# A change to a kernel

A Trainium2 kernel in raw Bass. Each change is traced through the code before it is run; then its result is given, and at the end why.

## The inputs

From the reference program:

~~~python
kernel_name = 'mk_gnn_resnorm_d1_gnn_r32_bc97b8'
_drawn_inputs = setup_inputs
def setup_inputs(seed: int=0):
    np.random.seed(seed)
    _w = jnp.asarray
    def _rec_inputs():
        import jax
        import jax.numpy as jnp
        _gk = jax.random.key(seed)
        x = -0.000202 + 1 * jax.random.normal(jax.random.fold_in(_gk, 1), (3125, 128), jnp.float32)
        _s = jax.random.randint(jax.random.fold_in(_gk, 2), (50000,), 0, 3125, jnp.int32)
        _d = jax.random.randint(jax.random.fold_in(_gk, 3), (50000,), 0, 3125, jnp.int32)
        _loop = jnp.arange(3125, dtype=jnp.int32)
        src = jnp.concatenate([_s, _d, _loop])
        dst = jnp.concatenate([_d, _s, _loop])
        _o = jnp.argsort(dst, stable=True)
        src = src[_o]
        dst = dst[_o]
        edge_attr_16 = -1.40915e-05 + 1.00011 * jax.random.normal(jax.random.fold_in(_gk, 12), (103125, 16), jnp.float32)
        return (x, src, dst, edge_attr_16)
    x, src, dst, edge_attr_16 = _rec_inputs()
    def _L0_gnn_setup():
        import jax, jax.numpy as jnp
        import numpy as np
        N_NODES = 50000
        N_EDGES = 20000
        HIDDEN = 128
        EDGE_FEATS = 16
        NUM_LAYERS = 4
        NUM_GRAPHS = 64
        LN_EPS = 1e-05
        key = jax.random.key(seed)
        ks = jax.random.split(key, 12)
        s = 1.0 / np.sqrt(HIDDEN)
        se = 1.0 / np.sqrt(EDGE_FEATS)
        return {'x': jax.random.normal(ks[0], (N_NODES, HIDDEN), jnp.float32), 'batch_index': jnp.sort(jax.random.randint(ks[1], (N_NODES,), 0, NUM_GRAPHS)), 'edge_index': jax.random.randint(ks[2], (2, N_EDGES), 0, N_NODES), 'edge_attr': jax.random.normal(ks[3], (N_EDGES, EDGE_FEATS), jnp.float32), 'We': jax.random.uniform(ks[4], (EDGE_FEATS, HIDDEN), jnp.float32, -se, se), 'be': jax.random.uniform(ks[5], (HIDDEN,), jnp.float32, -se, se), 'W1': jax.random.uniform(ks[6], (NUM_LAYERS, HIDDEN, HIDDEN), jnp.float32, -s, s), 'b1': jax.random.uniform(ks[7], (NUM_LAYERS, HIDDEN), jnp.float32, -s, s), 'W2': jax.random.uniform(ks[8], (NUM_LAYERS, HIDDEN, HIDDEN), jnp.float32, -s, s), 'b2': jax.random.uniform(ks[9], (NUM_LAYERS, HIDDEN), jnp.float32, -s, s), 'ln_g': jnp.ones((NUM_LAYERS, HIDDEN), jnp.float32), 'ln_b': jnp.zeros((NUM_LAYERS, HIDDEN), jnp.float32)}
    _L0_gnn_all = _L0_gnn_setup()
    _L0_gnn_in = {k: v for k, v in _L0_gnn_all.items() if k in ('We', 'be', 'W1', 'b1', 'W2', 'b2', 'ln_g', 'ln_b')}
    del _L0_gnn_all
    return {'x': x, 'src': src, 'dst': dst, 'edge_attr_16': edge_attr_16, 'L0_gnn_We': _L0_gnn_in['We'], 'L0_gnn_be': _L0_gnn_in['be'], 'L0_gnn_W1': _L0_gnn_in['W1'], 'L0_gnn_b1': _L0_gnn_in['b1'], 'L0_gnn_W2': _L0_gnn_in['W2'], 'L0_gnn_b2': _L0_gnn_in['b2'], 'L0_gnn_ln_g': _L0_gnn_in['ln_g'], 'L0_gnn_ln_b': _L0_gnn_in['ln_b']}
def setup_inputs(seed=0):
    import zlib
    import numpy as np
    out = dict(_drawn_inputs(seed))
    spreads = {'L0_gnn_ln_g': (1.0, 0.2), 'L0_gnn_ln_b': (0.0, 0.1)}
    factors = {'L0_gnn_b1': 8.0, 'L0_gnn_b2': 8.0}
    for name, (base, spread) in spreads.items():
        noise = np.random.default_rng([zlib.crc32(name.encode()), seed]).standard_normal(out[name].shape)
        drawn = base * np.exp(spread * noise) if base else spread * noise
        out[name] = jnp.asarray(drawn.astype(out[name].dtype))
    for name, factor in factors.items():
        out[name] = (out[name] * factor).astype(out[name].dtype)
    return out
~~~

## The kernel

This version passes the check below. Parts that the changes do not touch are left out, as marked.

~~~python
import concourse.bass as bass
from concourse import mybir
from contextlib import ExitStack
F32 = mybir.dt.float32
BF16 = mybir.dt.bfloat16
FP8 = mybir.dt.float8e4
U8 = mybir.dt.uint8
I32 = mybir.dt.int32
ALU = mybir.AluOpType
ACT = mybir.ActivationFunctionType
AX = mybir.AxisListType
NODES, HID = 3125, 128
EDGES, FEATS = 103125, 16
LAYERS = 4
EPS = 1e-5
P = 128
NB = 125
BLOCKS = NODES // NB
BPG = 5
GROUPS = BLOCKS // BPG
GN = NB * BPG
GF = BPG * HID
GA, GB = 3 * NB, 2 * NB
EPP = 29
CE = P * EPP
CHUNKS = -(-EDGES // CE)
TAIL0 = EDGES - CE
OVERLAP = (CHUNKS - 1) * CE - TAIL0
DIRECT = 6
SORTED = EPP - DIRECT
SPARE = 1
FILLED = BLOCKS + SPARE
FETCHED = SPARE + DIRECT
TILES = FILLED + DIRECT
SLOTS = P * TILES
SORT_SLOTS = P * FILLED
ROWS = SORT_SLOTS + P * SORTED
REC = 20
TB = 4
BATCHES = -(-TILES // TB)
ACT_BATCHES = BLOCKS // TB
RING = 4
FIRST_PART = 17
AHEAD = 2
WIN = 128
ZW = NODES + WIN
WINDOWS = -(-NODES // WIN)
PAIRS = CHUNKS // 2
STACK = 6 * FEATS
NO_BLOCK, NOWHERE = 31.0, -1.0e6
# ... lines 51 to 53 left out
    def __init__(self, eng, sem):
        self.eng, self.sem, self.base, self.n = eng, sem, 0, 0
    def at(self, base):
        self.base, self.n = base, 0
    def __call__(self, ins):
        self.n += 1
        ins.then_inc(self.sem, 1)
        self.eng.wait_ge(self.sem, self.base + self.n)
def gnn_kernel(nc, x, src, dst, attr, we, be, w1, b1, w2, b2, ln_g, ln_b, out):
    ctx = ExitStack()
    with ctx:
        def sb(name, shape, dt=F32):
            return ctx.enter_context(nc.sbuf_tensor(name, shape, dt))
        def sem(name):
            return ctx.enter_context(nc.semaphore(name))
        table = nc.dram_tensor("table", (NODES, HID), F32, kind="Internal").ap()
        records = nc.dram_tensor("records", (CHUNKS * ROWS, REC), F32, kind="Internal").ap()
        stacks = nc.dram_tensor("stacks", (CHUNKS, STACK, SLOTS), BF16, kind="Internal").ap()
        picks = nc.dram_tensor("picks", (CHUNKS, NB, BLOCKS * P), U8, kind="Internal").ap()
# ... lines 73 to 75 left out
        before = sb("before", [P, P], BF16)
# ... lines 77 to 103 left out
        zeros = sb("zeros", [P, FILLED * REC])
        EC = CHUNKS * EPP
        src_i = sb("src_i", [P, EC], I32)
        dst_i = sb("dst_i", [P, EC], I32)
        block_all = sb("block_f", [P, EC + SORTED])
        block_f = block_all[:, 0:EC]
        dst_f = sb("dst_f", [P, EC])
        tmp_a = sb("tmp_a", [P, EC])
        tmp_b = sb("tmp_b", [P, EC])
        tmp_i = sb("tmp_i", [P, EC], I32)
        base_i = tmp_i[:, :].rearrange("p (k t) -> p k t", t=EPP)
        meta = sb("meta", [P, EC, 4])
# ... lines 116 to 145 left out
        pick_now = [sb(f"pick_now{n}", [NB, BLOCKS * P], FP8) for n in range(2)]
        spare_now = [sb(f"spare_now{n}", [P, FETCHED], I32) for n in range(2)]
        gath = [sb(f"gath{n}", [P, FETCHED * HID]) for n in range(2)]
        msg = [sb(f"msg{n}", [P, TB * HID]) for n in range(RING)]
# ... lines 150 to 154 left out
        z_cols = sb("z_cols", [P, ZW])
        after_ranks = meta[:, :, :].rearrange("p e w -> p (e w)")
        rest = [after_ranks[0:NB, n * GF:(n + 1) * GF] for n in range(2)]
        hid = after_ranks[:, 2 * GF:2 * GF + GN]
        zn = [tmp_a[0:NB, 0:GF], tmp_b[0:NB, 0:GF]]
        stats = sb("stats", [NB, BPG, 6])
        mv = [sb(f"mv{n}", [NB, BPG, 2]) for n in range(2)]
        std = [sb(f"std{n}", [NB, BPG]) for n in range(2)]
        rstd = [sb(f"rstd{n}", [NB, BPG]) for n in range(2)]
        shift = [sb(f"shift{n}", [NB, BPG]) for n in range(2)]
        g_attr = rec[0][:, :, :].rearrange("p t w -> p (t w)")[:, 0:EPP * FEATS]
        g_src = sb("g_src", [P, 1], I32)
        g_dst = sb("g_dst", [P, 1])
        g_feat = sb("g_feat", [P, FEATS])
        g_cols = sb("g_cols", [FEATS, P])
        g_rows = gath[0][:, 0:HID]
        g_msg = msg[0][:, 0:HID]
        g_hot = hot[0][:, 0, :]
        psum = ctx.enter_context(nc.psum_tensor("psum", [P, 8 * 512], F32))
        bank = lambda n, m=1: psum[:, n * 512:(n + m) * 512]
        p_hid, p_z2, p_tr = bank(0, 2), [bank(2, 2), bank(4, 2)], bank(6, 2)
        p_win = [bank(4), bank(5)]
        p_before = [bank(6), bank(7)]
        s_const = sem("consts_made")
        s_zero = sem("zeros_made")
        s_ends = sem("ends_loaded")
        s_x = sem("x_loaded")
        s_we = sem("we_loaded")
        s_par = sem("params_loaded")
        s_cleared = sem("records_cleared")
        s_prep = sem("prep_steps")
        s_prep_pe = sem("prep_products")
        s_masked = sem("overlap_masked")
        s_attr = [sem(f"attr_loaded{n}") for n in range(2)]
        s_rank = sem("rank_steps")
        s_tot = sem("totals_ready")
        s_pre = sem("totals_before")
        s_row = sem("rows_ready")
        s_scat = [sem(f"records_scattered{n}") for n in range(2)]
        s_slot = sem("slots_loaded")
        s_slotfree = sem("slots_used")
        s_unp = sem("unpack_steps")
        s_stackrows = sem("stack_rows_ready")
        s_local = sem("locals_ready")
        s_bc = sem("locals_spread")
# ... lines 200 to 252 left out
        table_view = table.rearrange("(c b p) f -> c p b f", p=NB, b=BPG)
        rec_view = records.rearrange("(k r) w -> k r w", r=ROWS)
        def blocks(ap):
            return ap.rearrange("p (b f) -> p b f", b=BPG)
        def apart(eng):
            eng.sem_inc(s_apart, 1)
        def flat_free(a):
            return a[:, :, :].rearrange("p b t -> p (b t)")
        def flat(a):
            return a.rearrange("(o n) -> o n", o=1)
        def attr_of(k):
            if isinstance(k, int) and k == CHUNKS - 1:
                a = attr[TAIL0:EDGES, :]
            else:
                a = attr[bass.ds(k * CE, CE), :]
            return a.rearrange("(p t) f -> p t f", t=EPP)
        blk = ctx.enter_context(nc.Block())
        @blk.sync
        def _(sp):
            for rows, e in ((dst_i, dst), (src_i, src)):
                last = (CHUNKS - 1) * EPP
                sp.dma_start(rows[:, 0:last].rearrange("p (k t) -> p k t", t=EPP),
                             e[0:(CHUNKS - 1) * CE].rearrange("(k p t) -> p k t", p=P, t=EPP)).then_inc(s_ends, 16)
                sp.dma_start(rows[:, last:EC], e[TAIL0:EDGES].rearrange("(p t) -> p t", t=EPP)).then_inc(s_ends, 16)
            for n in range(2):
                sp.dma_start(rec[n][:, :, 0:FEATS], attr_of(n)).then_inc(s_attr[n], 16)
            for c in range(GROUPS):
                sp.dma_start(blocks(x_rows[:, c, :]), x_view[c]).then_inc(s_x, 16)
            sp.dma_start(be_all[:, :], flat(be).to_broadcast((NB, HID))).then_inc(s_x, 16)
            sp.dma_start(we_f[:, :], we).then_inc(s_we, 16)
            for n in range(STACK // FEATS):
                sp.dma_start(we_rows[n * FEATS:(n + 1) * FEATS, 0, :], we).then_inc(s_we, 16)
            sp.wait_ge(s_zero, 1)
            sp.dma_start(rec_view[:, 0:SORT_SLOTS, :].rearrange("k (p j) w -> p k (j w)", p=P),
                         zeros[:, :].unsqueeze(1).to_broadcast((P, CHUNKS, FILLED * REC))).then_inc(s_cleared, 16)
            sp.dma_start(w12[:, :].rearrange("p (l n) -> p l n", l=LAYERS)[:, :, 0:HID], w1.rearrange("l k n -> k l n")).then_inc(s_par, 16)
            sp.dma_start(w12[:, :].rearrange("p (l n) -> p l n", l=LAYERS)[:, :, HID:2 * HID], w2.rearrange("l k n -> k l n")).then_inc(s_par, 16)
            with nc.allow_non_contiguous_dma(reason="512 biases, once"):
                sp.dma_start(b1_cols[:, :], b1.rearrange("l n -> n l")).then_inc(s_par, 16)
            sp.dma_start(b2_rows[:, :], b2.rearrange("(o l) n -> o (l n)", o=1).to_broadcast((3, LAYERS * HID))).then_inc(s_par, 16)
            for rows, par in ((g_all, ln_g), (b_all, ln_b)):
                sp.dma_start(rows[:, :], par.rearrange("(o l) n -> o (l n)", o=1).to_broadcast((NB, LAYERS * HID))).then_inc(s_par, 16)
            def store_table(first):
                for c in range(GROUPS):
                    sp.wait_ge(s_tab, first + c + 1)
                    sp.dma_start(table_view[c], blocks(tab_rows[:, c, :])).then_inc(s_table, 16)
            store_table(0)
            def read_slots(k, s, use):
                sp.wait_ge(s_slotfree, k + 1)
                sp.wait_ge(s_attr[s], use * 16)
                sp.wait_ge(s_row, k + 1)
                sp.dma_start(slots[:, FILLED:TILES, :], rec[s][:, SORTED:EPP, :]).then_inc(s_slot, 16)
                sp.wait_ge(s_scat[s], use * (16 * SORTED))
                sp.dma_start(slots[:, 0:FILLED, :].rearrange("p j w -> p (j w)"),
                             rec_view[bass.ds(k, 1), 0:SORT_SLOTS, :].rearrange("o (p j) w -> p (o j w)", p=P)).then_inc(s_slot, 16)
            with sp.Fori(0, PAIRS - 2) as i:
                for s in range(2):
# ... lines 310 to 321 left out
            def load_chunk(l, k, s):
                sp.wait_ge(s_sum, ((l + 1) * CHUNKS + k - 1) * BATCHES)
                sp.dma_start(stack_now[s][:, :], stacks[bass.ds(k, 1)].rearrange("o a b -> (o a) b")).then_inc(s_str[s], 16)
                sp.dma_start(pick_now[s][:, :].bitcast(U8), picks[bass.ds(k, 1)].rearrange("o a b -> (o a) b")).then_inc(s_str[s], 16)
# ... lines 326 to 346 left out
        def _(pool):
            G = nc.gpsimd
            G.memset(zeros[:, :], 0.0).then_inc(s_zero, 1)
            G.iota(iota_i[:, :], pattern=[[1, P]], base=0, channel_multiplier=0)
            G.iota(part_i[:, :], pattern=[[0, 1]], base=0, channel_multiplier=1)
            G.iota(base_i, pattern=[[ROWS, CHUNKS], [0, EPP]], base=0, channel_multiplier=0)
            G.iota(lost_i[:, :], pattern=[[P, SORTED]], base=0, channel_multiplier=1)
            G.memset(ident[:, :], 0.0)
            G.memset(ones[:, :], 1.0).then_inc(s_const, 1)
            pool.wait_ge(s_const, 1)
            G.affine_select(out=ident[:, :], in_=ident[:, :], compare_op=ALU.not_equal, fill=1.0,
                            base=0, pattern=[[-1, P]], channel_multiplier=1)
            G.affine_select(out=before_f[:, :], in_=ones[:, :], compare_op=ALU.is_gt, fill=0.0,
                            base=0, pattern=[[1, P]], channel_multiplier=-1).then_inc(s_const, 1)
            last = slice((CHUNKS - 1) * EPP, EC)
            def mask(ap, fill):
                return G.affine_select(out=ap, in_=ap, compare_op=ALU.is_ge, fill=fill,
                                       base=-OVERLAP, pattern=[[1, EPP]], channel_multiplier=EPP)
            pool.wait_ge(s_masked, 1)
            mask(meta[:, last, 1], 0.0)
            mask(dst_f[:, last], NOWHERE).then_inc(s_masked, 1)
            pool.wait_ge(s_masked, 3)
            mask(block_f[:, last], NO_BLOCK).then_inc(s_masked, 1)
            pool.wait_ge(s_cleared, 16)
            def scatter_records(s, tiles):
                for t in tiles:
                    G.indirect_dma_start(out=records, out_offset=bass.IndirectOffsetOnAxis(ap=row_i[s][:, t:t + 1], axis=0),
                                         in_=rec[s][:, t, :], in_offset=None).then_inc(s_scat[s], 16)
            def records_there(k, s, use):
                pool.wait_ge(s_attr[s], use * 16)
                pool.wait_ge(s_row, k + 1)
                apart(pool)
            def scatter_and_gather(k, s, use, use_before):
                records_there(k, s, use)
                scatter_records(s, range(0, FIRST_PART))
                pool.wait_ge(s_table, 16 * GROUPS)
                gather_spare(1 - s, use_before)
                scatter_records(s, range(FIRST_PART, SORTED))
            def gather_spare(s, use):
                pool.wait_ge(s_staged[s], use)
                apart(pool)
                for t in range(FETCHED):
                    G.indirect_dma_start(out=gath[s][:, t * HID:(t + 1) * HID], out_offset=None, in_=table,
                                         in_offset=bass.IndirectOffsetOnAxis(ap=spare_now[s][:, t:t + 1], axis=0),
                                         ).then_inc(s_gath[s], 16)
            records_there(0, 0, 1)
            scatter_records(0, range(SORTED))
            with pool.Fori(0, PAIRS - 1) as i:
                scatter_and_gather(i * 2 + 1, 1, i + 1, i + 1)
                scatter_and_gather(i * 2 + 2, 0, i + 2, i + 1)
            scatter_and_gather(CHUNKS - 1, 1, PAIRS, PAIRS)
            gather_spare(1, PAIRS)
            pool.wait_ge(s_flag, 1)
            flag = pool.value_load(flag_i[0:1, 0:1])
            with pool.Fori(0, LAYERS) as l:
                with pool.If(0 < flag):
                    with pool.Fori(0, EC) as n:
                        pool.wait_ge(s_gtile, l * EC + n + 1)
                        apart(pool)
                        G.indirect_dma_start(out=g_rows, out_offset=None, in_=table,
                                             in_offset=bass.IndirectOffsetOnAxis(ap=g_src[:, 0:1], axis=0)).then_inc(s_ggath, 16)
                n = (l + 1) * GROUPS
                for c in range(GROUPS + 2):
                    if c < GROUPS:
                        pool.wait_ge(s_h, n + c - GROUPS + 1)
                        G.tensor_tensor(out=tab_rows[:, c, :], in0=h_rows[:, c, :], in1=be_wide[:, :], op=ALU.add).then_inc(s_tab, 1)
                    if 1 <= c <= GROUPS:
                        cols = slice((c - 1) * GF, c * GF)
                        pool.wait_ge(s_parts, n + max(c - 2, 0))
                        pool.wait_ge(s_part1, n - GROUPS + c)
                        G.tensor_tensor(out=rest[c % 2][:, :], in0=tab_rows[:, c - 1, :], in1=parts[:, 0, cols], op=ALU.subtract).then_inc(s_rest, 1)
                    if c >= 2:
                        cols = slice((c - 2) * GF, (c - 1) * GF)
                        pool.wait_ge(s_part2, n - GROUPS + c - 1)
                        G.tensor_tensor(out=parts[:, 2, cols], in0=rest[(c - 1) % 2][:, :], in1=parts[:, 1, cols], op=ALU.subtract).then_inc(s_parts, 1)
                with pool.If(l < LAYERS - 1):
                    pool.wait_ge(s_table, (l + 2) * (16 * GROUPS))
                    apart(pool)
                    with pool.Fori(0, PAIRS) as i:
                        for s in range(2):
                            gather_spare(s, (l + 1) * PAIRS + i + 1)
        def start_sums(act, c, count):
            act.wait_ge(s_htr, count)
            nc.scalar.copy(z_cols[:, c * GN:(c + 1) * GN].rearrange("p (b n) -> p b n", b=BPG),
                           blocks(p_tr[:, 0:GF])[:, :, 0:NB]).then_inc(s_zc, 1)
        @blk.scalar
        def _(act):
            S = nc.scalar
            for c in range(GROUPS):
                start_sums(act, c, c + 1)
            def relu_batches(c, last_step):
                for b in range(ACT_BATCHES):
                    act.wait_ge(s_sc, c * BATCHES + b + 1)
                    act.wait_ge(s_sum, c * BATCHES + b + 1)
                    S.activation(msg[b % RING][:, :], bank(b % RING), ACT.Relu).then_inc(s_act, 1)
                    if b == 1:
                        last_step()
            def save_chunk(k, s):
                for b in range(4):
                    act.wait_ge(s_strp, k * 4 + b + 1)
                    lo, hi = b * 8, min(b * 8 + 8, TILES)
                    S.copy(stack_now[s][:, lo * P:hi * P], bank(2 + b % 2).bitcast(BF16)[0:STACK, 0:(hi - lo) * P]).then_inc(s_stc, 1)
                act.wait_ge(s_stc, (k + 1) * 4)
                act.dma_start(stacks[bass.ds(k, 1)].rearrange("o a b -> (o a) b"), stack_now[s][:, :]).then_inc(s_saved, 16)
                act.wait_ge(s_pick, (k + 1) * 7)
                act.dma_start(picks[bass.ds(k, 1)].rearrange("o a b -> (o a) b"), pick_now[s][:, :].bitcast(U8)).then_inc(s_saved, 16)
# ... lines 453 to 461 left out
            def stage(k, s):
                S.copy(spare_now[s][:, :], spare_src[:, bass.ds(k * FETCHED, FETCHED)]).then_inc(s_staged[s], 1)
            def deviation(c, count):
                act.wait_ge(s_var, count)
                S.activation(std[c % 2][:, :], mv[c % 2][:, :, 1], ACT.Sqrt, bias=eps[:, 0:1]).then_inc(s_std, 1)
            def normalize(c, count, z, to):
                act.wait_ge(s_scale, count)
                for b in range(BPG):
                    row = slice(b * HID, (b + 1) * HID)
                    last = S.activation(to[:, row], z[:, row], ACT.Identity, bias=shift[c % 2][:, b:b + 1], scale=rstd[c % 2][:, b:b + 1])
                last.then_inc(s_norm, 1)
            stage(0, 0)
            with act.Fori(0, LAYERS) as l:
# ... lines 475 to 477 left out
                def hidden_relu(c):
                    act.wait_ge(s_hidp, n + c + 1)
                    if c:
                        act.wait_ge(s_z2p, n + c)
                    apart(act)
                    bias = b1_cols[:, bass.ds(l, 1)]
                    S.activation(hid[:, 0:GA], p_hid[:, 0:GA], ACT.Relu, bias=bias)
                    S.activation(hid[:, GA:GN], p_hid[:, 512:512 + GB], ACT.Relu, bias=bias).then_inc(s_hid, 1)
# ... lines 486 to 508 left out
                            def next_rows():
                                act.wait_ge(s_left, c * 2 + 1)
                                apart(act)
                                stage(k + 1, 1 - s)
# ... lines 513 to 518 left out
        def _(dve):
            V = nc.vector
            TT = V.tensor_tensor
# ... lines 522 to 526 left out
            V.memset(most[:, :], 0.0)
            V.memset(block_all[:, EC:], NO_BLOCK)
            dve.sem_inc(s_slotfree, 1)
            dve.sem_inc(s_savefree, 2)
            dve.sem_inc(s_left, 1)
            dve.sem_inc(s_added, 2)
            dve.sem_inc(s_gfree, 1)
            dve.sem_inc(s_gz, 1)
            dve.wait_ge(s_const, 2)
            V.tensor_copy(iota_f[:, :], iota_i[:, :])
            V.tensor_copy(part_f[:, :], part_i[:, :])
            V.tensor_copy(base_f[:, :], tmp_i[:, :])
            V.tensor_copy(ident_b[:, :], ident[:, :])
            V.tensor_copy(lost_f[:, :], lost_i[:, :])
            prep(V.tensor_copy(before[:, :], before_f[:, :]))
            dve.wait_ge(s_ends, 64)
            prep(V.tensor_copy(dst_f[:, :], dst_i[:, :]))
            by_chunk = lambda a: a.rearrange("p (k t) -> p k t", t=EPP)
            V.tensor_reduce(ends[:, 0, :], by_chunk(dst_f[:, :]), axis=AX.X, op=ALU.min)
            prep(V.tensor_reduce(ends[:, 1, :], by_chunk(dst_f[:, :]), axis=AX.X, op=ALU.max))
            dve.wait_ge(s_prep_pe, 1)
            V.tensor_reduce(span[:, 0:1], bank(0)[0:CHUNKS, 0:P], axis=AX.X, op=ALU.min)
            prep(V.tensor_reduce(span[:, 1:2], bank(0)[0:CHUNKS, P:2 * P], axis=AX.X, op=ALU.max))
            prep(TT(out=span[:, 2:3], in0=span[:, 1:2], in1=span[:, 0:1], op=ALU.subtract))
            dve.wait_ge(s_prep_pe, 2)
            V.tensor_copy(first_i[:, :], bank(1)[0:1, 0:CHUNKS])
            prep(V.tensor_copy(first_row[:, :], bank(1)[0:1, 0:2 * CHUNKS]))
            dve.wait_ge(s_prep_pe, 3)
            prep(V.tensor_copy(first_all[:, :], bank(0)[:, 0:CHUNKS]))
            V.memset(meta[:, :, 3], 0.0)
            prep(V.scalar_tensor_tensor(out=meta[:, :, 1].rearrange("p (k t) -> p k t", t=EPP), in0=by_chunk(dst_f[:, :]), scalar=1.0,
                                        in1=first_all[:, :].unsqueeze(2).to_broadcast((P, CHUNKS, EPP)), op0=ALU.add, op1=ALU.subtract))
            dve.sem_inc(s_masked, 1)
            prep(V.tensor_copy(tmp_a[:, :], src_i[:, :]))
            prep(V.tensor_scalar(tmp_i[:, :], tmp_a[:, :], 1.0 / NB, 0.5 / NB - 0.5, ALU.mult, ALU.add))
            prep(V.tensor_copy(block_f[:, :], tmp_i[:, :]))
            prep(V.scalar_tensor_tensor(out=tmp_a[:, :], in0=block_f[:, :], scalar=-float(NB), in1=tmp_a[:, :], op0=ALU.mult, op1=ALU.add))
            prep(V.tensor_scalar(tmp_b[:, :], tmp_a[:, :], 0.0, None, ALU.is_lt))
            prep(V.scalar_tensor_tensor(out=tmp_b[:, :], in0=tmp_a[:, :], scalar=float(NB), in1=tmp_b[:, :], op0=ALU.is_ge, op1=ALU.subtract))
            TT(out=block_f[:, :], in0=block_f[:, :], in1=tmp_b[:, :], op=ALU.add)
            prep(V.scalar_tensor_tensor(out=tmp_a[:, :], in0=tmp_b[:, :], scalar=-float(NB), in1=tmp_a[:, :], op0=ALU.mult, op1=ALU.add))
            dve.wait_ge(s_masked, 2)
            V.tensor_copy(meta[:, :, 2].bitcast(I32), src_i[:, :])
            V.tensor_scalar(meta[:, :, 0], tmp_a[:, :], 1.0, None, ALU.add).then_inc(s_masked, 1)
            dve.wait_ge(s_masked, 4)
            OWN_STEPS, RANK_STEPS = 2, 15
            rank = Chain(dve, s_rank)
            def rank_own(k):
                rank.at(k * RANK_STEPS)
                rank(TT(out=own[:, :, :], in0=block_all[:, bass.ds(k * EPP, SORTED)].unsqueeze(1).to_broadcast((P, BLOCKS, SORTED)),
                        in1=iota_f[:, 0:BLOCKS].unsqueeze(2).to_broadcast((P, BLOCKS, SORTED)), op=ALU.is_equal))
                rank(V.tensor_tensor_scan(flat_free(run), flat_free(goes_on), flat_free(own), 0.0, ALU.mult, ALU.add))
                dve.sem_inc(s_tot, 1)
            def rank_blocks(k):
                rank.at(k * RANK_STEPS + OWN_STEPS)
                dve.wait_ge(s_pre, 2 * k + 1)
                rank(TT(out=rank_w[:, :, :], in0=run[:, :, :], in1=p_before[0][:, 0:BLOCKS].unsqueeze(2).to_broadcast((P, BLOCKS, SORTED)), op=ALU.add))
                rank(TT(out=rank_w[:, :, :], in0=rank_w[:, :, :], in1=own[:, :, :], op=ALU.mult))
            def rank_over(k):
                rank(V.tensor_reduce(rank1[:, :], rank_w[:, :, :].rearrange("p b t -> p t b"), axis=AX.X, op=ALU.add))
                rank(V.tensor_scalar(over[:, :], rank1[:, :], float(P + 1), None, ALU.is_ge))
                rank(V.tensor_tensor_scan(over_run[:, :], ones[:, 0:SORTED], over[:, :], 0.0, ALU.mult, ALU.add))
                dve.sem_inc(s_tot, 1)
            def rank_rows(k, s):
                edges = bass.ds(k * EPP, SORTED)
                dve.wait_ge(s_pre, 2 * k + 2)
                V.tensor_scalar(tile_f[:, :], block_f[:, edges], -1.0, float(BLOCKS), ALU.mult, ALU.add)
                rank(V.scalar_tensor_tensor(out=rr[:, :], in0=over_run[:, :], scalar=p_before[1][:, 0:1], in1=rank1[:, :], op0=ALU.add, op1=ALU.subtract))
                TT(out=tile_f[:, :], in0=tile_f[:, :], in1=over[:, :], op=ALU.mult)
                rank(TT(out=rr[:, :], in0=rr[:, :], in1=over[:, :], op=ALU.mult))
                TT(out=tile_f[:, :], in0=tile_f[:, :], in1=block_f[:, edges], op=ALU.add)
                rank(TT(out=rr[:, :], in0=rr[:, :], in1=rank1[:, :], op=ALU.add))
                TT(out=most[:, :], in0=most[:, :], in1=rr[:, :], op=ALU.max)
                V.tensor_scalar(bad_f[:, :], rr[:, :], float(P + 1), None, ALU.is_ge)
                rank(V.scalar_tensor_tensor(out=row_f[:, :], in0=rr[:, :], scalar=float(FILLED), in1=tile_f[:, :], op0=ALU.mult, op1=ALU.add))
                V.scalar_tensor_tensor(out=bad_f[:, :], in0=rank1[:, :], scalar=1.0, in1=bad_f[:, :], op0=ALU.is_lt, op1=ALU.add)
                rank(V.tensor_scalar(up[:, :], row_f[:, :], -1.0, float(SORT_SLOTS + FILLED), ALU.mult, ALU.add))
                V.tensor_scalar(row_f[:, :], row_f[:, :], -float(FILLED), None, ALU.add)
                rank(TT(out=up[:, :], in0=up[:, :], in1=lost_f[:, :], op=ALU.add))
                rank(TT(out=up[:, :], in0=up[:, :], in1=bad_f[:, :], op=ALU.mult))
                rank(TT(out=row_f[:, :], in0=row_f[:, :], in1=up[:, :], op=ALU.add))
                V.tensor_copy(rec[s][:, :, FEATS:REC].bitcast(I32), meta[:, bass.ds(k * EPP, EPP), :].bitcast(I32))
                TT(out=row_i[s][:, :], in0=row_f[:, :], in1=base_f[:, edges], op=ALU.add).then_inc(s_row, 1)
                assert rank.n == RANK_STEPS - OWN_STEPS
            UNPACK_STEPS = 4
            unp = Chain(dve, s_unp)
            def unpack_chunk(k, s):
# ... lines 614 to 619 left out
                V.tensor_copy(local_b[:, :], slots[:, 0:BLOCKS, FEATS]).then_inc(s_local, 1)
                V.tensor_copy(spare_now[s][:, :], slots[:, BLOCKS:TILES, FEATS + 2].bitcast(I32)).then_inc(s_staged[s], 1)
                unp(V.tensor_copy(stack(0), feat))
                unp(TT(out=a_left[:, :, :], in0=feat, in1=stack(0), op=ALU.subtract))
                V.tensor_copy(stack(1), stack(0))
                V.tensor_copy(stack(2), stack(0))
                unp(V.tensor_copy(stack(3), a_left[:, :, :]))
                V.tensor_copy(stack(4), stack(3))
                unp(TT(out=stack(5), in0=a_left[:, :, :], in1=stack(3), op=ALU.subtract))
                dve.sem_inc(s_stackrows, 1)
                V.tensor_copy(targets[:, bass.ds(k * TILES, TILES)], slots[:, :, FEATS + 1])
                V.tensor_copy(spare_src[:, bass.ds(k * FETCHED, FETCHED)], slots[:, BLOCKS:TILES, FEATS + 2].bitcast(I32)).then_inc(s_slotfree, 1)
                for b in range(7):
                    lo, hi = b * 4 * P, min(b * 4 + 4, BLOCKS) * P
                    dve.wait_ge(s_bc, k * 7 + b + 1)
                    apart(dve)
                    V.tensor_scalar(pick_now[s][:, lo:hi], bank(4 + b % 2)[0:NB, 0:hi - lo], part1[0:NB, 0:1], None, ALU.is_equal,
                                    saturate=False).then_inc(s_pick, 1)
                assert unp.n == UNPACK_STEPS
            V.tensor_scalar(iota1[:, :], iota_f[:, :], 1.0, None, ALU.add)
            prep(V.tensor_scalar(part1[:, :], part_f[:, :], 1.0, None, ALU.add))
            for k in range(2):
                rank_own(k)
                rank_blocks(k)
                rank_over(k)
                rank_rows(k, k)
            dve.wait_ge(s_we, 16 * (1 + STACK // FEATS))
            wr = we_rows
            prep(V.tensor_copy(we_stack[:, :], wr[:, 0, :]))
            prep(V.tensor_copy(wr[:, 1, :], we_stack[:, :]))
            prep(TT(out=wr[:, 3, :], in0=wr[:, 0, :], in1=wr[:, 1, :], op=ALU.subtract))
            prep(V.tensor_copy(we_stack[:, :], wr[:, 3, :]))
            prep(V.tensor_copy(wr[:, 2, :], we_stack[:, :]))
            prep(TT(out=wr[:, 3, :], in0=wr[:, 3, :], in1=wr[:, 2, :], op=ALU.subtract))
            for part in range(3):
                V.memset(part_sel[:, part:part + 1], 0.0)
            prep(V.tensor_scalar(part_sel[:, 3:4], part_f[0:STACK, :], 0.0, None, ALU.mult))
            for part, rows in enumerate(((0, 3, 5), (1, 4), (2,))):
                for r in rows:
                    prep(V.tensor_scalar(part_sel[:, 3:4], part_f[0:STACK, :], float(r * FEATS), None, ALU.is_ge))
                    prep(V.scalar_tensor_tensor(out=part_sel[:, 3:4], in0=part_f[0:STACK, :], scalar=float((r + 1) * FEATS),
                                                in1=part_sel[:, 3:4], op0=ALU.is_lt, op1=ALU.mult))
                    prep(TT(out=part_sel[:, part:part + 1], in0=part_sel[:, part:part + 1], in1=part_sel[:, 3:4], op=ALU.add))
            prep(V.tensor_scalar(wr[:, 0, :], wr[:, 1, :], part_sel[:, 0:1], None, ALU.mult))
            prep(V.scalar_tensor_tensor(out=wr[:, 0, :], in0=wr[:, 2, :], scalar=part_sel[:, 1:2], in1=wr[:, 0, :], op0=ALU.mult, op1=ALU.add))
            prep(V.scalar_tensor_tensor(out=we_stack[:, :], in0=wr[:, 3, :], scalar=part_sel[:, 2:3], in1=wr[:, 0, :], op0=ALU.mult, op1=ALU.add))
            dve.wait_ge(s_x, 16 * (GROUPS + 1))
            prep(V.tensor_copy(be_wide[:, :].rearrange("p (b f) -> p b f", b=BPG), be_all[:, :].unsqueeze(1).to_broadcast((NB, BPG, HID))))
            for c in range(GROUPS):
                cols = slice(c * GF, (c + 1) * GF)
                V.tensor_copy(h_rows[:, c, :], x_rows[:, c, :])
                TT(out=tab_rows[:, c, :], in0=x_rows[:, c, :], in1=be_wide[:, :], op=ALU.add).then_inc(s_tab, 1)
                dve.wait_ge(s_tab, c + 1)
                prep(V.tensor_copy(parts[:, 0, cols], tab_rows[:, c, :]))
                prep(TT(out=zn[1], in0=tab_rows[:, c, :], in1=parts[:, 0, cols], op=ALU.subtract))
                prep(V.tensor_copy(parts[:, 1, cols], zn[1]))
                TT(out=parts[:, 2, cols], in0=zn[1], in1=parts[:, 1, cols], op=ALU.subtract).then_inc(s_parts, 1)
                dve.wait_ge(s_parts, c + 1)
            def one_hot(k, c, b):
                n = min(TB, TILES - b * TB)
                dve.wait_ge(s_sc, c * BATCHES + b + 1)
                TT(out=hot[b % RING][:, 0:n, :], in0=iota1[:, :].unsqueeze(1).to_broadcast((P, n, WIN)),
                   in1=targets[:, bass.ds(k * TILES + b * TB, n)].unsqueeze(2).to_broadcast((P, n, WIN)),
                   op=ALU.is_equal).then_inc(s_hot, 1)
            def fetched(s, c, b, use):
# ... lines 685 to 696 left out
            def add_window(s, c, node):
                dve.wait_ge(s_sc, (c + 1) * BATCHES + RING)
                TT(out=z_cols[:, bass.ds(node, WIN)], in0=z_cols[:, bass.ds(node, WIN)], in1=p_win[s][:, 0:WIN],
                   op=ALU.add).then_inc(s_added, 1)
                dve.wait_ge(s_added, c + 3)
                apart(dve)
            def first_node(k):
                return dve.value_load(first_i[0:1, bass.ds(k, 1)], min_val=0, max_val=NODES - 1)
            def edge_chunk(k, s, c, use):
                for b in range(1, BATCHES):
                    if b == 4:
                        node = first_node(k)
                    one_hot(k, c, b)
                    if b >= ACT_BATCHES:
                        fetched(s, c, b, use)
                one_hot(k + 1, c + 1, 0)
                add_window(s, c, node)
            left, high = tmp_a[0:3, 0:LAYERS * HID], tmp_b[0:3, 0:LAYERS * HID]
            V.memset(ones_b[:, :], 1.0)
            for n in range(3):
                V.tensor_scalar(part_is[:, n:n + 1], part_f[0:3, :], float(n), None, ALU.is_equal)
            dve.wait_ge(s_par, 16 * 6)
            prep(V.tensor_copy(b2_parts[:, :], b2_rows[:, :]))
            prep(V.tensor_copy(high, b2_parts[:, :]))
            prep(TT(out=left, in0=b2_rows[:, :], in1=high, op=ALU.subtract))
            V.tensor_scalar(b2_rows[:, :], high, part_is[:, 0:1], None, ALU.mult)
            prep(V.tensor_copy(b2_parts[:, :], left))
            prep(V.tensor_copy(high, b2_parts[:, :]))
            prep(TT(out=left, in0=left, in1=high, op=ALU.subtract))
            prep(V.scalar_tensor_tensor(out=b2_rows[:, :], in0=high, scalar=part_is[:, 1:2], in1=b2_rows[:, :], op0=ALU.mult, op1=ALU.add))
            prep(V.scalar_tensor_tensor(out=b2_parts[:, :], in0=left, scalar=part_is[:, 2:3], in1=b2_rows[:, :], op0=ALU.mult, op1=ALU.add))
            dve.wait_ge(s_zc, GROUPS)
            rank_own(2)
            with dve.Fori(0, PAIRS - 1) as i:
                for s in range(2):
                    k = i * 2 + s
                    unpack_chunk(k, s)
                    one_hot(k, k, 0)
                    rank_blocks(k + 2)
                    rank_over(k + 2)
                    one_hot(k, k, 1)
                    rank_rows(k + 2, s)
                    for b in range(2, BATCHES):
                        if b == 4:
                            node = first_node(k)
                        if b == 5:
                            rank_own(k + 3)
                        one_hot(k, k, b)
# ... lines 745 to 772 left out
            UPD_STEPS = 4
            def by_layer(ap, l):
                return ap[:, bass.ds(l * HID, HID)].unsqueeze(1).to_broadcast((NB, BPG, HID))
            def statistics(z, c):
                for b in range(BPG):
                    last = V.bn_stats(stats[:, b, :], z[:, b * HID:(b + 1) * HID])
                upd(last)
                apart(dve)
                for b in range(BPG):
                    last = V.bn_aggr(mv[c % 2][:, b, :], stats[:, b, :])
                last.then_inc(s_var, 1)
            def scale(c, count):
                dve.wait_ge(s_std, count)
                upd(V.reciprocal(rstd[c % 2][:, :], std[c % 2][:, :]))
                V.scalar_tensor_tensor(out=shift[c % 2][:, :], in0=mv[c % 2][:, :, 0], scalar=-1.0, in1=rstd[c % 2][:, :],
                                       op0=ALU.mult, op1=ALU.mult).then_inc(s_scale, 1)
            with dve.Fori(0, LAYERS) as l:
                with dve.If(0 < flag):
# ... lines 791 to 795 left out
                    with dve.Fori(0, CHUNKS) as k:
                        dve.wait_ge(s_gattr, (l * CHUNKS + k + 1) * 16)
                        apart(dve)
                        with dve.Fori(0, EPP) as t:
# ... lines 800 to 803 left out
                            V.tensor_copy(g_dst[:, :], dst_f[:, bass.ds(at, 1)])
                            V.tensor_copy(g_src[:, :], src_i[:, bass.ds(at, 1)]).then_inc(s_gtile, 1)
                            dve.wait_ge(s_gtr, n + 1)
                            V.tensor_copy(g_cols[:, :], bank(0)[0:FEATS, 0:P]).then_inc(s_gcols, 1)
# ... lines 808 to 854 left out
        def _(pe):
            T = nc.tensor
            def transpose_h(rows):
                for b in range(BPG):
                    last = T.transpose(p_tr[:, b * HID:b * HID + NB], rows[:, b * HID:(b + 1) * HID], ident[0:NB, 0:NB])
                last.then_inc(s_htr, 1)
            pe.wait_ge(s_const, 2)
            pe.wait_ge(s_prep, 3)
# ... lines 863 to 875 left out
            def blocks_before(k):
                pe.wait_ge(s_tot, 2 * k + 1)
                T.matmul(p_before[0][:, 0:BLOCKS], before[:, :], run[:, :, SORTED - 1], start=True, stop=True).then_inc(s_pre, 1)
            def over_before(k):
                pe.wait_ge(s_tot, 2 * k + 2)
                T.matmul(p_before[1][:, 0:1], before[:, :], over_run[:, SORTED - 1:SORTED], start=True, stop=True).then_inc(s_pre, 1)
            def unpack_products(k):
                pe.wait_ge(s_local, k + 1)
                for b in range(7):
                    if b >= 2:
                        pe.wait_ge(s_pick, k * 7 + b - 1)
                    for j in range(b * 4, min(b * 4 + 4, BLOCKS)):
                        last = T.matmul(bank(4 + b % 2)[:, (j % 4) * P:(j % 4 + 1) * P], local_b[:, j:j + 1].to_broadcast((P, P)),
                                        ident_b[:, :], start=True, stop=True)
                    last.then_inc(s_bc, 1)
                pe.wait_ge(s_stackrows, k + 1)
                for b in range(4):
                    if b >= 2:
                        pe.wait_ge(s_stc, k * 4 + b - 1)
                    for j in range(b * 8, min(b * 8 + 8, TILES)):
                        last = T.transpose(bank(2 + b % 2).bitcast(BF16)[0:STACK, (j % 8) * P:(j % 8 + 1) * P],
                                           stack_rows[:, j, :], ident_b[:, :])
                    last.then_inc(s_strp, 1)
            pe.sem_inc(s_sc, RING)
            def sums(b, s, parts_base):
                if parts_base is not None and b < ACT_BATCHES:
                    pe.wait_ge(s_parts, parts_base + min((b + 1) * TB - 1, BLOCKS - 1) // BPG + 1)
                    apart(pe)
                for j in range(b * TB, min((b + 1) * TB, TILES)):
                    to = bank(b % RING)[:, (j - b * TB) * HID:(j - b * TB + 1) * HID]
                    if j < BLOCKS:
                        for part in range(3):
                            T.matmul(to, pick_now[s][:, j * P:(j + 1) * P], parts[:, part, j * HID:(j + 1) * HID],
                                     start=(part == 0), stop=False)
                    last = T.matmul(to, stack_now[s][:, j * P:(j + 1) * P], we_stack[:, :], start=(j >= BLOCKS), stop=True)
                last.then_inc(s_sum, 1)
            def scatter(b, s, c):
                pe.wait_ge(s_hot, c * BATCHES + b + 1)
                if b < ACT_BATCHES:
                    pe.wait_ge(s_act, c * ACT_BATCHES + b + 1)
                else:
                    pe.wait_ge(s_left, c * 2 + (b - ACT_BATCHES) + 2)
                for j in range(b * TB, min((b + 1) * TB, TILES)):
                    m = j - b * TB
                    last = T.matmul(p_win[s][:, 0:WIN], msg[b % RING][:, m * HID:(m + 1) * HID], hot[b % RING][:, m, :],
                                    start=(j == 0), stop=(j == TILES - 1))
                last.then_inc(s_sc, 1)
            def edge_chunk(s, c, parts_base=None, next_loaded=None):
                for b in range(BATCHES):
                    if b + AHEAD < BATCHES:
                        sums(b + AHEAD, s, parts_base)
                    elif next_loaded is not None:
                        if b + AHEAD == BATCHES:
                            pe.wait_ge(s_str[1 - s], next_loaded)
                            apart(pe)
                        sums(b + AHEAD - BATCHES, 1 - s, None)
                    if b == 0:
                        pe.wait_ge(s_added, c + 1)
                    scatter(b, s, c)
# ... lines 935 to 939 left out
            def sort_and_edge_chunk(k, s, ranked):
                if ranked is not None:
                    blocks_before(ranked)
                unpack_products(k)
                pe.wait_ge(s_stc, (k + 1) * 4)
                pe.wait_ge(s_pick, (k + 1) * 7)
                apart(pe)
                if ranked is not None:
                    over_before(ranked)
                for b in range(AHEAD):
                    sums(b, s, None)
                edge_chunk(s, k)
# ... lines 952 to 960 left out
            with pe.Fori(0, LAYERS) as l:
                with pe.If(0 < flag):
                    for c in range(GROUPS):
                        pe.wait_ge(s_gz, l * GROUPS + c + 1)
                        for b in range(BPG):
                            last = T.transpose(p_tr[:, b * HID:b * HID + NB], h_rows[:, c, b * HID:(b + 1) * HID], ident[0:NB, 0:NB])
                        last.then_inc(s_gtrh, 1)
                    with pe.Fori(0, EC) as t:
                        n = l * EC + t
# ... lines 970 to 975 left out
                        with pe.Fori(0, WINDOWS) as w:
                            pe.wait_ge(s_ghot, n * WINDOWS + w + 1)
                            T.matmul(p_win[0][:, 0:WIN], g_msg, g_hot, start=True, stop=True).then_inc(s_gwin, 1)
                    pe.wait_ge(s_gadd, (l + 1) * (EC * WINDOWS))
                    apart(pe)
                def hidden(c):
                    T.matmul(p_hid[:, 0:GA], w_now[:, 0:HID], z_cols[:, c * GN:c * GN + GA], start=True, stop=True)
                    T.matmul(p_hid[:, 512:512 + GB], w_now[:, 0:HID], z_cols[:, c * GN + GA:(c + 1) * GN],
                             start=True, stop=True).then_inc(s_hidp, 1)
                def new_h(c):
                    pe.wait_ge(s_h, l * GROUPS + c + 1)
                    pe.wait_ge(s_zc, (l + 1) * GROUPS + c)
                    transpose_h(h_rows[:, c, :])
# ... lines 989 to 992 left out
                for c in range(GROUPS):
# ... lines 994 to 998 left out
                    for b in range(BPG):
                        T.matmul(z[:, b * HID:(b + 1) * HID], ones_b[:, :], b2_parts[:, bass.ds(l * HID, HID)], start=True, stop=False)
                        last = T.matmul(z[:, b * HID:(b + 1) * HID], hid[:, b * NB:(b + 1) * NB], w_now[:, HID:2 * HID],
                                        start=False, stop=True)
                    last.then_inc(s_z2p, 1)
                    if c + 1 < GROUPS:
                        hidden(c + 1)
# ... lines 1006 to 1022 left out
_INS = ["x", "src", "dst", "edge_attr_16", "L0_gnn_We", "L0_gnn_be", "L0_gnn_W1", "L0_gnn_b1", "L0_gnn_W2", "L0_gnn_b2",
        "L0_gnn_ln_g", "L0_gnn_ln_b"]
def kernel(**inputs):
# ... lines 1026 to 1031 left out
    for name in _INS:
        a = _np.ascontiguousarray(inputs[name])
        arrays[f"in_{name}"] = a
        args.append(nc.dram_tensor(f"in_{name}", a.shape, _mybir.dt.from_np(a.dtype), kind="ExternalInput").ap())
    args.append(nc.dram_tensor("out", (NODES, HID), F32, kind="ExternalOutput").ap())
# ... lines 1037 to 1040 left out
~~~

## The check

Each version is built for the chip and then run in the instruction-level simulator with its race detector on. The run must end, and the outputs must be finite and agree with the reference within bounds. A version can fail by a data race, a semaphore race, a deadlock, NaN or inf, wrong values, a read of memory that it has not written, or a refusal by the build. The simulator fills memory that was never written with NaN and refuses most reads of bytes that still belong to an earlier tile. The race detector takes semaphore waits and drains, with what follows from them, as order. Queue order serves between TensorE's matmuls and transposes, except in the row-tile case below; on another engine it does not order a compute instruction's write after an earlier compute instruction's read, whatever the distance. It also counts as data races, when nothing orders them, two engines on one PSUM bank and 32-partition quadrant, reads included; two matmuls from different row tiles of one tiling mode into one bank and quadrant; and two Pool instructions in which different Q7 cores both read or both write the same 16 partitions, the cores being counted from each operand's start partition. A wait on an engine's compute instruction covers its earlier compute instructions. Most reads of SBUF or PSUM bytes last written under another tensor's name are refused, padding included.

## Change 1, to the kernel above

~~~diff
--- before.py
+++ after.py
@@ -283,8 +283,9 @@
             for n in range(STACK // FEATS):
                 sp.dma_start(we_rows[n * FEATS:(n + 1) * FEATS, 0, :], we).then_inc(s_we, 16)
             sp.wait_ge(s_zero, 1)
-            sp.dma_start(rec_view[:, 0:SORT_SLOTS, :].rearrange("k (p j) w -> p k (j w)", p=P),
-                         zeros[:, :].unsqueeze(1).to_broadcast((P, CHUNKS, FILLED * REC))).then_inc(s_cleared, 16)
+            for lo, hi in ((0, 2), (2, CHUNKS)):
+                sp.dma_start(rec_view[lo:hi, 0:SORT_SLOTS, :].rearrange("k (p j) w -> p k (j w)", p=P),
+                             zeros[:, :].unsqueeze(1).to_broadcast((P, hi - lo, FILLED * REC))).then_inc(s_cleared, 16)
             sp.dma_start(w12[:, :].rearrange("p (l n) -> p l n", l=LAYERS)[:, :, 0:HID], w1.rearrange("l k n -> k l n")).then_inc(s_par, 16)
             sp.dma_start(w12[:, :].rearrange("p (l n) -> p l n", l=LAYERS)[:, :, HID:2 * HID], w2.rearrange("l k n -> k l n")).then_inc(s_par, 16)
             with nc.allow_non_contiguous_dma(reason="512 biases, once"):
@@ -391,6 +392,7 @@
                                          ).then_inc(s_gath[s], 16)
             records_there(0, 0, 1)
             scatter_records(0, range(SORTED))
+            pool.wait_ge(s_cleared, 32)
             with pool.Fori(0, PAIRS - 1) as i:
                 scatter_and_gather(i * 2 + 1, 1, i + 1, i + 1)
                 scatter_and_gather(i * 2 + 2, 0, i + 2, i + 1)
@@ -539,6 +541,7 @@
             V.tensor_copy(ident_b[:, :], ident[:, :])
             V.tensor_copy(lost_f[:, :], lost_i[:, :])
             prep(V.tensor_copy(before[:, :], before_f[:, :]))
+            V.memset(meta[:, :, 3], 0.0)
             dve.wait_ge(s_ends, 64)
             prep(V.tensor_copy(dst_f[:, :], dst_i[:, :]))
             by_chunk = lambda a: a.rearrange("p (k t) -> p k t", t=EPP)
@@ -553,22 +556,22 @@
             prep(V.tensor_copy(first_row[:, :], bank(1)[0:1, 0:2 * CHUNKS]))
             dve.wait_ge(s_prep_pe, 3)
             prep(V.tensor_copy(first_all[:, :], bank(0)[:, 0:CHUNKS]))
-            V.memset(meta[:, :, 3], 0.0)
             prep(V.scalar_tensor_tensor(out=meta[:, :, 1].rearrange("p (k t) -> p k t", t=EPP), in0=by_chunk(dst_f[:, :]), scalar=1.0,
                                         in1=first_all[:, :].unsqueeze(2).to_broadcast((P, CHUNKS, EPP)), op0=ALU.add, op1=ALU.subtract))
             dve.sem_inc(s_masked, 1)
-            prep(V.tensor_copy(tmp_a[:, :], src_i[:, :]))
-            prep(V.tensor_scalar(tmp_i[:, :], tmp_a[:, :], 1.0 / NB, 0.5 / NB - 0.5, ALU.mult, ALU.add))
-            prep(V.tensor_copy(block_f[:, :], tmp_i[:, :]))
-            prep(V.scalar_tensor_tensor(out=tmp_a[:, :], in0=block_f[:, :], scalar=-float(NB), in1=tmp_a[:, :], op0=ALU.mult, op1=ALU.add))
-            prep(V.tensor_scalar(tmp_b[:, :], tmp_a[:, :], 0.0, None, ALU.is_lt))
-            prep(V.scalar_tensor_tensor(out=tmp_b[:, :], in0=tmp_a[:, :], scalar=float(NB), in1=tmp_b[:, :], op0=ALU.is_ge, op1=ALU.subtract))
-            TT(out=block_f[:, :], in0=block_f[:, :], in1=tmp_b[:, :], op=ALU.add)
-            prep(V.scalar_tensor_tensor(out=tmp_a[:, :], in0=tmp_b[:, :], scalar=-float(NB), in1=tmp_a[:, :], op0=ALU.mult, op1=ALU.add))
-            dve.wait_ge(s_masked, 2)
-            V.tensor_copy(meta[:, :, 2].bitcast(I32), src_i[:, :])
-            V.tensor_scalar(meta[:, :, 0], tmp_a[:, :], 1.0, None, ALU.add).then_inc(s_masked, 1)
-            dve.wait_ge(s_masked, 4)
+            def sources(e):
+                a, b, block = tmp_a[:, e], tmp_b[:, e], block_f[:, e]
+                V.tensor_copy(meta[:, e, 2].bitcast(I32), src_i[:, e])
+                prep(V.tensor_copy(a, src_i[:, e]))
+                prep(V.tensor_scalar(tmp_i[:, e], a, 1.0 / NB, 0.5 / NB - 0.5, ALU.mult, ALU.add))
+                prep(V.tensor_copy(block, tmp_i[:, e]))
+                prep(V.scalar_tensor_tensor(out=a, in0=block, scalar=-float(NB), in1=a, op0=ALU.mult, op1=ALU.add))
+                prep(V.tensor_scalar(b, a, 0.0, None, ALU.is_lt))
+                prep(V.scalar_tensor_tensor(out=b, in0=a, scalar=float(NB), in1=b, op0=ALU.is_ge, op1=ALU.subtract))
+                prep(TT(out=block, in0=block, in1=b, op=ALU.add))
+                prep(V.scalar_tensor_tensor(out=a, in0=b, scalar=-float(NB), in1=a, op0=ALU.mult, op1=ALU.add))
+                prep(V.tensor_scalar(meta[:, e, 0], a, 1.0, None, ALU.add))
+            sources(slice(0, 2 * EPP))
             OWN_STEPS, RANK_STEPS = 2, 15
             rank = Chain(dve, s_rank)
             def rank_own(k):
@@ -643,6 +646,9 @@
                 rank_blocks(k)
                 rank_over(k)
                 rank_rows(k, k)
+            sources(slice(2 * EPP, EC))
+            dve.sem_inc(s_masked, 1)
+            dve.wait_ge(s_masked, 4)
             dve.wait_ge(s_we, 16 * (1 + STACK // FEATS))
             wr = we_rows
             prep(V.tensor_copy(we_stack[:, :], wr[:, 0, :]))
~~~

### Trace

1. The diff, in order.
 - Sync: the clear of `records` becomes two DMAs, chunks 0 to 1 and chunks 2 to 27, each adding 16 to `s_cleared`.
 - Pool: a new `pool.wait_ge(s_cleared, 32)` stands after chunk 0's scatters. The earlier `pool.wait_ge(s_cleared, 16)` stays.
 - Vector: the memset of `meta[:, :, 3]` moves before `dve.wait_ge(s_ends, 64)`.
 - Vector: the source block becomes `sources(e)`, first over columns 0:58. It touches `tmp_a`, `tmp_b`, `tmp_i`, `block_f`, and `meta` words 0 and 2. The waits for `s_masked` 2 and 4 leave this place.
 - Vector: after the two ranks, `sources(slice(58, EC))`, then `sem_inc(s_masked, 1)` and `wait_ge(s_masked, 4)`.

2. Sizes. CE = 128·29 = 3712 and CHUNKS = ceil(103125/3712) = 28, so EC = 812 and PAIRS = 14. FILLED = 26, SORT_SLOTS = 3328, ROWS = 3328 + 128·23 = 6272. The first clear covers `rec_view[0:2]` and the second `rec_view[2:28]`. Together they name the same bytes as the old DMA. The broadcast source is `(P, 2, 520)` and `(P, 26, 520)`; the destinations, seen as "k p (j w)", become p, k, 520 with matching counts. Both are reads of `zeros` after `sp.wait_ge(s_zero, 1)`. No shape fault appears.

3. Do chunks 0 and 1 of `sources` supply everything that ranks 0 and 1 read? `rank_own(0)` reads `block_all` columns 0:23 and `rank_own(1)` reads 29:52. `rank_rows` reads `block_f` at the same ranges and copies `meta` columns 0:29 and 29:58. Word 0 is written by the last prep step, word 2 by the first copy of `sources` (covered by the following prep wait), word 1 by the earlier `scalar_tensor_tensor`, and word 3 by the moved memset, covered by the prep waits after it. All are inside 0:58, and the overlap mask concerns only columns 783:812. These reads are supplied.

4. Does the new `sources` miss a dependency inside itself? `block` is now written under prep before the next step reads `a` and `b`. The final `tensor_scalar` reads `a` after its prep wait. `tmp_i` shares bytes with `base_i`, but `V.tensor_copy(base_f[:, :], tmp_i[:, :])` came before the waited `before` copy, so the first write to `tmp_i` is ordered after that read. The second call writes columns 58:812, disjoint from everything rank 0 or 1 can still be reading. The pad `block_all[:, EC:]` is not touched. All steps there are ordered.

5. `s_masked`, by hand. Vector makes it 1 after word 1. Pool waits for 1, masks `meta[:, last, 1]` and `dst_f[:, last]`, and makes it 2. Vector's later `sem_inc` follows the last prep wait of the second `sources`, so it cannot signal early; Pool's wait for 3 needs all three increments. Pool masks `block_f[:, last]` and makes it 4, on which Vector waits. The first later reader of a last-chunk column comes in the loops after that wait. No value can be met by the wrong set of increments, since 3 and 4 are each the full total so far.

6. The removed `dve.wait_ge(s_masked, 2)` also kept Vector's writes of `meta` words 0 and 2 behind Pool's mask of word 1. Do they now collide? An entry of `meta` has four fp32 words, 16 bytes. Pool reads and writes bytes 4 to 7 of each entry; Vector writes bytes 0 to 3 and 8 to 11. `dst_f` is not touched by `sources`. The accesses interleave without sharing a byte, so no race by bytes. The moved memset writes bytes 12 to 15 and is ordered before the first `s_masked` increment by prep waits.

7. The s_prep chain gains steps after `first_all`. The printed wait `pe.wait_ge(s_prep, 3)` concerns `ends`, whose position (third prep) is unchanged. The neighbouring TensorE waits are left out and not guessed at; the three products they serve come before `sources`. Later uses of `tmp_b` as `zn[1]` start after `sources` has drained through its last prep wait. That place holds.

8. Now `s_cleared`. Sync issues clear A (chunks 0 and 1) and at once clear B (chunks 2 to 27), with no wait between. Both have `.then_inc(s_cleared, 16)`. Pool's first wait is for 16, after which `records_there(0, 0, 1)` and 23 indirect scatters write rows of chunk 0. Does 16 mean that A has landed? The Trainium skill's page on DMA says a DMA's 16 comes as separate +1 completions from up to 16 engines, and that with two DMAs in flight on one semaphore a wait for the first can pass on the second's early completions. It also says that completion is not FIFO for one issuing engine.

9. In numbers: A may have completed on 15 engines, giving 15. B then completes on one engine, giving 16. The wait passes while A's last share of chunk 0 is still being written. On HWDGE a DMA that uses fewer than 16 engines posts its remainder at once, which could only bring the count up sooner; here the outer dimension of 128 partitions gives k = 16. Either way the value 16 lies between the totals 0 and 32 and belongs to no particular DMA.

10. Does something else order A before the scatters? `s_attr[0]` comes from loads issued earlier on Sync, before the clears. `s_row` comes from Vector, which in the path to rank 0 never waits on anything issued after the clears. The `apart(pool)` increment adds no wait on them. The new wait for 32 stands after the scatters of chunk 0, so it protects only chunks 1 onward. The first wait stays open.

11. Is this sharing usual elsewhere in the kernel? The printed waits take whole totals: `s_ends` at 64 for four DMAs, `s_x` at 96 for six, `s_we` at 112 for seven, `s_table` at 80 for five. Attribute loads of two buffers use two semaphores. The wait for `s_cleared` at 16 of 32 is the only printed partial one with both DMAs in flight.

12. Do the scatters of chunk 0 also race with B? Their target rows lie below 6272, while B starts at row 12544. The passing loop likewise keeps `read_slots` of one chunk beside the scatters of the next, so disjoint rows are distinguished. The remaining memory exposure is A against chunk 0's scatters, and it follows from the ambiguous wait.

13. Weighing. The splitting of `sources` holds, with the removed wait of step 6 the lesser risk. The open fault is that the wait for 16 can be met by increments of either clear. It exists on every schedule as an ambiguity, before any damaged row is needed. The forecast is a semaphore race on `s_cleared`; a data race on chunk 0's records is the next possible form.

Verdict before the run: it fails with a semaphore race (chance of passing: 14 in 100).

### Result

The version failed with a semaphore race.

~~~text
SemaphoreRace: Pool (I-349) waits for semaphore $106 records_cleared >= 16, which can be met by SP (I-72) (incremented it to 16) and also by SP (I-73) (incremented it to 32): on hardware the wait may pass after either.
~~~

## Trying a fix

Steps 8 and 9 found it: I-349 is Pool's wait for `records_cleared` 16, I-72 and I-73 are Sync's two clears, both counted on semaphore $106. The repair gives each clear its own count; a wait for 32 before chunk 0 would undo the split.

~~~diff
--- before.py
+++ after.py
@@ -183,4 +183,5 @@
         s_par = sem("params_loaded")
         s_cleared = sem("records_cleared")
+        s_cleared_rest = sem("records_cleared_rest")
         s_prep = sem("prep_steps")
         s_prep_pe = sem("prep_products")
@@ -284,7 +285,7 @@
                 sp.dma_start(we_rows[n * FEATS:(n + 1) * FEATS, 0, :], we).then_inc(s_we, 16)
             sp.wait_ge(s_zero, 1)
-            for lo, hi in ((0, 2), (2, CHUNKS)):
+            for lo, hi, done in ((0, 2, s_cleared), (2, CHUNKS, s_cleared_rest)):
                 sp.dma_start(rec_view[lo:hi, 0:SORT_SLOTS, :].rearrange("k (p j) w -> p k (j w)", p=P),
-                             zeros[:, :].unsqueeze(1).to_broadcast((P, hi - lo, FILLED * REC))).then_inc(s_cleared, 16)
+                             zeros[:, :].unsqueeze(1).to_broadcast((P, hi - lo, FILLED * REC))).then_inc(done, 16)
             sp.dma_start(w12[:, :].rearrange("p (l n) -> p l n", l=LAYERS)[:, :, 0:HID], w1.rearrange("l k n -> k l n")).then_inc(s_par, 16)
             sp.dma_start(w12[:, :].rearrange("p (l n) -> p l n", l=LAYERS)[:, :, HID:2 * HID], w2.rearrange("l k n -> k l n")).then_inc(s_par, 16)
@@ -393,5 +394,5 @@
             records_there(0, 0, 1)
             scatter_records(0, range(SORTED))
-            pool.wait_ge(s_cleared, 32)
+            pool.wait_ge(s_cleared_rest, 16)
             with pool.Fori(0, PAIRS - 1) as i:
                 scatter_and_gather(i * 2 + 1, 1, i + 1, i + 1)
~~~

Each clear now ends at 16 on its own semaphore, so each Pool wait names one DMA. Chunk 0's scatters follow the first clear and later chunks follow both. One more semaphore is needed, and a left-out use of `s_cleared` would still see a total of 16. The remaining risk is a hidden fault in the split `sources`: Pool's mask beside Vector's writes of neighbouring `meta` words, or a left-out `s_prep` count. The printed order supports passing. Chance of passing: 85 in 100.

The patched version passed the check.

The run confirms that one semaphore per clear closes the race and that no hidden fault fails the check; the patched version was not run on a chip. It cures the fault and adds no order between the clears: they stay in flight together, and nothing of the change is given up. Pool's `pool.wait_ge(s_masked, 3)` still holds chunk 0's scatters until the second `sources` ends, so that wait and its mask could be moved below them.

## Why change 1 failed

The rule comes from the message and from the Trainium skill's page on DMA: a count that two DMAs in flight can both fill identifies neither until it reaches their full total. In the kernel before the change one DMA made the whole 16, so the wait meant that the whole clear had landed. A chip is exposed too: a late zero write of the first clear could land over a record that chunk 0's scatter has stored. That damage was not run.

The trace in hindsight. The forecast before the first run was right. Step 8 decided it by setting the wait for 16 against two unwaited clears, and step 9 gave the count. Step 10 correctly found that `s_attr`, `s_row` and `apart(pool)` do not order the first clear before chunk 0's scatters.

The data race on chunk 0's records, named second in step 13, was not reported; the patched version closes it too, since `s_cleared` at 16 now means the first clear alone. The lesser risk of step 6 was not reported either, and the patched version passed without the dropped `dve.wait_ge(s_masked, 2)`. The left-out TensorE waits of step 7 brought no fault in that run.

To carry over. When one DMA is split into several on the same semaphore, check every wait on it: a wait below the new total, with the parts in flight together, identifies none of them, so a part that is awaited alone needs its own semaphore, or must have landed before the next part is issued.
